# A change to a kernel

A Trainium2 kernel in raw Bass. Each change is traced through the code before it is run; then its result is given, and at the end why.

## The inputs

The reference program's inputs, by name, type and shape:

~~~text
x: float32 [8, 112, 512]
ctx_2048: float32 [8, 375, 512]
L0_attn_W_K: float32 [16, 128, 512]
L0_attn_W_Q: float32 [16, 128, 512]
L0_attn_W_V: float32 [16, 128, 512]
L0_attn_W_O: float32 [512, 2048]
L0_xattn_Wq: float32 [512, 512]
L0_xattn_Wk: float32 [512, 512]
L0_xattn_Wv: float32 [512, 512]
L0_ffn_gate_w: float32 [8, 512]
L0_ffn_expert_gate: float32 [8, 352, 512]
L0_ffn_expert_up: float32 [8, 352, 512]
L0_ffn_expert_down: float32 [8, 512, 352]
L0_ffn_shared_gate: float32 [704, 512]
L0_ffn_shared_up: float32 [704, 512]
L0_ffn_shared_down: float32 [512, 704]
~~~

## The kernel

This version passes the check below. Parts that the changes do not touch are left out, as marked.

~~~python
from contextlib import ExitStack
import concourse.bass as bass
from concourse import mybir
F32 = mybir.dt.float32
F32R = mybir.dt.float32r
U32 = mybir.dt.uint32
ALU = mybir.AluOpType
ACT = mybir.ActivationFunctionType
X = mybir.AxisListType.X
NB, T, D, NT = 8, 112, 512, 896
HT = NT // 2
KC = 4
NH, DH = 16, 128
M, MC, MS = 375, 3, 125
XH = 16
VW = 34
NE, NI = 8, 352
NS = 6
BS = 256
NBLK = (2 * NT + NE * (BS - 1)) // BS
IC = ((0, 128), (128, 128), (256, 96))
WE = KC * 2 * NI + 3 * D
class Queue:
    def __init__(self, name, sem):
        self.name, self.sem, self.n, self.ops, self.met = name, sem, 0, [], {}
    def needs(self, *tokens):
        for t in tokens:
            if t is None:
                continue
            if isinstance(t, list):
                self.needs(*t)
                continue
            key, sem, value = t
            if self.met.get(key, 0) < value:
                self.met[key] = value
                self.ops.append(("wait", sem, value))
    def __call__(self, fn, *tokens, inc=True):
        self.needs(*tokens)
        if inc:
            self.n += 1
            self.ops.append(("do", fn, self.sem))
            return (self.name, self.sem, self.n)
        self.ops.append(("do", fn, None))
        return None
    def load(self, fn, lane, *tokens):
        self.needs(*tokens)
        lane[2] += 16
        self.ops.append(("dma", fn, lane[1]))
        return (lane[0], lane[1], lane[2])
    def last(self):
        return (self.name, self.sem, self.n) if self.n else None
    def play(self, eng):
        for kind, a, b in self.ops:
            if kind == "wait":
                eng.wait_ge(a, b)
            elif kind == "dma":
                a(eng).then_inc(b, 16)
            elif b is None:
                a(eng)
            else:
                a(eng).then_inc(b, 1)
def decoder_layer(nc, x_d, ctx_d, wqk_d, wv_d, wo_d, wqx_d, wkv_d, gw_d, moe_d, wexp_d, ident_d, mask_d, cst_d,
                  out_d):
    stack = ExitStack()
    with stack:
        place = [nc.sbuf_base + 63 & ~63]
        top = nc.sbuf_usable_end & ~31
        def sb(name, shape, dt):
            n = 4
            for s in shape[1:]:
                n *= s
            t = nc.alloc_sbuf_tensor_at(name, shape, dt, offset=place[0])
            place[0] += n + 31 & ~31
            assert place[0] <= top, (name, place[0], top)
            return t
        banks = [stack.enter_context(nc.psum_tensor(f"bank{i}", [128, 512], F32)) for i in range(8)]
        def queue(name):
            return Queue(name, stack.enter_context(nc.semaphore("q_" + name)))
        pe, act, dve, pool, sp = (queue(n) for n in ("pe", "act", "dve", "pool", "sp"))
        def lane(name):
            return [name, stack.enter_context(nc.semaphore("d_" + name)), 0]
        def mm(out, w, m, start, stop, *needs, inc=False):
            return pe(lambda e: e.matmul(out, w, m, start=start, stop=stop), *needs, inc=inc)
        def mm3(out, w, m, first, last, *needs, inc=False):
            mm(out, w[0], m[0], first, False, *needs)
            mm(out, w[1], m[0], False, False)
            return mm(out, w[0], m[1], False, last, inc=inc)
        def tr(out, in_, idn, *needs, inc=False):
            return pe(lambda e: e.transpose(out, in_, idn), *needs, inc=inc)
        def copy_act(out, in_, *needs):
            return act(lambda e: e.activation(out, in_, ACT.Copy), *needs)
        def copy_dve(out, in_, *needs):
            return dve(lambda e: e.tensor_copy(out, in_), *needs)
        def tt(q, out, a, b, op, *needs):
            return q(lambda e: e.tensor_tensor(out, a, b, op), *needs)
        def split(out, src, *needs, lo=None):
            th = copy_act(out[0], src, *needs)
            return tt(lo or dve, out[1], src, out[0].bitcast(F32), ALU.subtract, th)
        def pair(name, shape):
            return sb(name + "_hi", shape, F32R), sb(name + "_lo", shape, F32R)
        def at(p, *idx):
            return p[0].__getitem__(idx), p[1].__getitem__(idx)
        ident = sb("ident", [128, 128], F32)
        xs = sb("xs", [T, NB, D], F32)
# ... lines 105 to 107 left out
        ve = sb("ve", [128, NB], F32)
        rstd = sb("rstd", [128, NB], F32)
# ... lines 110 to 117 left out
        slots_d = nc.dram_tensor("slots", (NBLK * BS, D), F32).ap()
        y_d = nc.dram_tensor("slots_out", (NBLK * BS, D), F32).ap()
        act(lambda e: e.preload_act_table_set("natural_log_exp_and_others"), inc=False)
        def rsqrt_start(y, v, t, *free):
            t = act(lambda e: e.activation(y, v, ACT.Ln), t, *free)
            return act(lambda e: e.activation(y, y, ACT.Exp, scale=-0.5), t)
        def rsqrt_end(y, v, tmp, t, *free):
            t = dve(lambda e: e.scalar_tensor_tensor(tmp, y, -0.5, y, ALU.mult, ALU.mult), t, *free)
            t = tt(dve, tmp, tmp, v, ALU.mult, t)
            return dve(lambda e: e.scalar_tensor_tensor(y, tmp, 1.5, y, ALU.add, ALU.mult), t)
        rt_free = [None, None]
        n_rt = [0]
        xn_use = [2]
        xn_free = [None, None]
        n_xn = [0]
        def ln_stats(rows, j, R, *needs):
            t = dve(lambda e: e.bn_stats(st[0:R, j, :], rows), *needs)
            t = dve(lambda e: e.bn_aggr(mv[0:R, j, :], st[0:R, j, :]), t)
            return dve(lambda e: e.tensor_scalar(ve[0:R, j:j + 1], mv[0:R, j, 1:2], 1e-5, None, ALU.add), t)
        def ln_scale(rows, j, R, t_rstd):
            i, r = n_xn[0] % xn_use[0], n_rt[0] % 2
            n_xn[0] += 1
            n_rt[0] += 1
            t = rt_free[r] = rsqrt_end(rstd[0:R, j:j + 1], ve[0:R, j:j + 1], rt[r][0:R, 0:1], t_rstd, rt_free[r])
            return i, dve(lambda e: e.tensor_scalar(xn[i][0:R, :], rows, mv[0:R, j, 0:1], rstd[0:R, j:j + 1],
                                                    ALU.subtract, ALU.mult), t, xn_free[i])
        def ln_turn(i, t, R, bank, free, x_free, at0):
            for k in range(KC):
                tp = tr(bank[:, k * R:(k + 1) * R], xn[i][0:R, k * 128:(k + 1) * 128], ident[0:R, 0:R],
                        t, t_id, free, inc=k == KC - 1)
            xn_free[i] = tp
            to = at(xT, slice(None), slice(None), slice(at0, at0 + R))
            src = bank[:, 0:KC * R].rearrange("p (k t) -> p k t", k=KC)
            return to, src, copy_act(to[0], src, tp, x_free)
        def ln_rest(to, src, t):
            return tt(dve, to[1], src, to[0].bitcast(F32), ALU.subtract, t)
        NA = 7
        xa = sb("xa", [128, NA, D], F32)
        mask = sb("mask", [T, T], F32)
        xn.append(sb("xn1", [128, D], F32))
        place_f = place[0]
        wqk_f = [sb(f"wqk_f{i}", [128, KC, 256], F32) for i in range(2)]
# ... lines 160 to 181 left out
        wkv = pair("wkv", [128, KC, 2, D])
        l_x = [lane(f"x{i}") for i in range(NA)]
        l_c, l_m = lane("ident"), lane("mask")
        l_wqk = [lane("wqk0"), lane("wqk1")]
        l_wv, l_wo, l_wx, l_wq, l_g, l_z = (lane(n) for n in ("wv", "wo", "wx", "wq", "g", "z"))
        wqk_stage = [None, None]
        wv_stage = wo_stage = None
        PJ, SB_, TB = banks[0:4], banks[4:6], banks[6:8]
        pj_free, s_free, tb_free = [None] * 4, [None] * 2, [None] * 2
        n_pj = [0]
        def pj_next():
            i = n_pj[0] % 4
            n_pj[0] += 1
            return i
        ISQ = 1.0 / float(DH) ** 0.5
        def prep_wqk(h, free):
            i = h % 2
            t = sp.load(lambda e: e.dma_start(wqk_f[i][:, :, :], wqk_d[h]), l_wqk[i], wqk_stage[i])
            t = split(at(wqk[i], slice(None)), wqk_f[i][:, :, :], t, free, lo=pool)
            wqk_stage[i] = t
            return t
        def prep_wv(p, free):
            nonlocal wv_stage
            t = sp.load(lambda e: e.dma_start(wv_f[:, :, :], wv_d[p]), l_wv, wv_stage)
            wv_stage = split(at(wv, slice(None)), wv_f[:, :, :], t, free, lo=pool)
            return wv_stage
        def prep_wo(p, free):
            nonlocal wo_stage
            t = sp.load(lambda e: e.dma_start(wo_f[:, :, :], wo_d[p]), l_wo, wo_stage)
            wo_stage = split(at(wo, slice(None)), wo_f[:, :, :], t, free, lo=pool)
            return wo_stage
        t_wqk = [None] * NH
        t_pj = [None] * NH
        t_qk = [None] * NH
        t_sc = [None] * NH
        t_x = []
        for j in range(4):
            t_x.append(sp.load(lambda e, j=j: e.dma_start(xa[:, j, :], x_d[j]), l_x[j]))
            if j == 0:
                t_id = sp.load(lambda e: e.dma_start(ident[:, :], ident_d), l_c)
        t_xT = [None] * NA
        t_rs = {}
        t_zt = pool(lambda e: e.memset(zt[:, :], 0.0))
        for j in range(4, NA):
            t_x.append(sp.load(lambda e, j=j: e.dma_start(xa[:, j, :], x_d[j]), l_x[j]))
        ln = {}
        for j in range(NA + 2):
            if j < NA:
                t = ln_stats(xa[:, j, :], j, 128, t_x[j])
                t_rs[j] = rsqrt_start(rstd[:, j:j + 1], ve[:, j:j + 1], t)
            if 1 <= j <= NA:
                i = j - 1
                ln[i] = ln_turn(*ln_scale(xa[:, i, :], i, 128, t_rs[i]), 128, TB[i % 2], tb_free[i % 2], None, 128 * i)
            if j >= 2:
                i = j - 2
                tb_free[i % 2] = t_xT[i] = ln_rest(*ln.pop(i))
            if j == 2:
                t_wqk[0] = prep_wqk(0, None)
        t_wvp = prep_wv(0, None)
        t_mask = sp.load(lambda e: e.dma_start(mask[:, :], mask_d), l_m)
        t_wqk[1] = prep_wqk(1, None)
        t_wop = prep_wo(0, None)
        def project_qk(h):
            w = wqk[h % 2]
            t_done = []
            for n in range(2):
                for j in range(2):
                    i = pj_next()
                    for k in range(KC):
                        t = mm3(PJ[i][:, 0:HT], at(w, slice(None), k, slice(j * 128, j * 128 + 128)),
                                at(xT, slice(None), k, slice(n * HT, n * HT + HT)), k == 0, k == KC - 1,
                                t_wqk[h], t_xT[3 * n + 3], pj_free[i], inc=k == KC - 1)
                    f = copy_act if j else copy_dve
                    pj_free[i] = f(qk[h % 2][:, j, n * HT:n * HT + HT], PJ[i][:, 0:HT], t, t_sc[h - 2] if h >= 2 else None)
                    t_done.append(pj_free[i])
            t_pj[h] = t
            t_qk[h] = t_done
        t_av = [None] * NH
        t_v = [None] * (NH // 2)
        def project_v(p):
            t_done = []
            for b in range(0, NB, 2):
                i = pj_next()
                for c in range(2):
                    for k in range(KC):
                        t = mm3(PJ[i][0:T, c * 256:c * 256 + 256],
                                at(xT, slice(None), k, slice((b + c) * T, (b + c + 1) * T)),
                                at(wv, slice(None), k, slice(None)), k == 0, k == KC - 1,
                                t_wvp, t_xT, pj_free[i], inc=k == KC - 1)
                f = copy_act if b % 4 else copy_dve
                pj_free[i] = f(vv[p % 2][:, b:b + 2, :], PJ[i][0:T, :].rearrange("p (c n) -> p c n", c=2), t,
                               t_av[2 * p - 3] if p >= 2 else None)
                t_done.append(pj_free[i])
            t_v[p] = t_done
            return t
# ... lines 277 to 296 left out
        def normalise(h):
            for g in range(2):
                t = dve(lambda e, g=g: e.reciprocal(rc[g][:, :], rs[g][:, :]), t_sm[g])
                t_pn[g] = tt(dve, pp[g][:, :, :], pp[g][:, :, :],
                             rc[g][:, :].unsqueeze(2).to_broadcast([T, 4, T]), ALU.mult, t)
        t_pt = [None, None]
        def transpose_p(h):
            for g in range(2):
                for c in range(4):
                    t = tr(TB[g][0:T, c * T:(c + 1) * T], pp[g][:, c, :], ident[0:T, 0:T], t_pn[g], tb_free[g],
                           inc=c == 3)
                t_pt_pe[g] = t
                f = copy_act if g else copy_dve
                tb_free[g] = t_pt[g] = f(pt[g][:, :], TB[g][0:T, 0:4 * T], t, t_av[h - 1] if h else None)
        t_wo_pe = None
        t_z = None
        def weighted_v(h):
            nonlocal t_z
            o = (h % 2) * 128
            t_done = [t_z]
            for g in range(2):
                i = pj_next()
                for c in range(4):
                    t = mm(PJ[i][:, c * T:(c + 1) * T], vv[h // 2 % 2][:, 4 * g + c, o:o + 128],
                           pt[g][:, c * T:(c + 1) * T], True, True, t_pt[g], t_v[h // 2], pj_free[i], inc=c == 3)
                pj_free[i] = split(at(zT, slice(None), h % 2, slice(g * HT, g * HT + HT)), PJ[i][:, 0:HT], t, t_wo_pe)
            t_av[h] = t
            t_z = pj_free[i]
        t_res = list(t_x)
        def project_o(p):
            nonlocal t_wo_pe
            for j in range(NA):
                i = pj_next()
                for c in range(2):
                    t = mm3(PJ[i][:, :], at(zT, slice(None), c, slice(j * 128, (j + 1) * 128)),
                            at(wo, slice(None), c, slice(None)), c == 0, c == 1, t_z, t_wop, pj_free[i], inc=c == 1)
                pj_free[i] = t_res[j] = tt(dve, xa[:, j, :], xa[:, j, :], PJ[i][:, :], ALU.add, t, t_res[j])
            t_wo_pe = t
        t_wkv = []
        def prep_wkv(k, stage):
            t = sp.load(lambda e: e.dma_start(wv_f[:, :, :].rearrange("p a n -> p (a n)"),
                                              wkv_d[:, k * 1024:(k + 1) * 1024]), l_wx, stage)
            t_wkv.append(split(at(wkv, slice(None), k), wv_f[:, :, :].rearrange("p (a b) n -> p a (b n)", a=2),
                               t, lo=pool))
        l_cx = [lane("cx0"), lane("cx1")]
        t_ctx = {}
        project_qk(0)
        t_vpe = project_v(0)
        scores(0)
        normalise(0)
        for h in range(NH):
            if h + 1 < NH:
                project_qk(h + 1)
            if h + 2 < NH:
                t_wqk[h + 2] = prep_wqk(h + 2, t_pj[h])
            if h % 2 == 0 and h + 2 < NH:
                t_wvp = prep_wv(h // 2 + 1, t_vpe)
            if h == 4:
                t_clear = sp.load(lambda e: e.dma_start(
                    slots_d.rearrange("(p r) (c d) -> p (r c) d", p=128, d=128),
                    zt[:, :].unsqueeze(1).to_broadcast([128, NBLK * BS // 32, 128])), l_z, t_zt)
            if h >= 13:
                prep_wkv(h - 13, t_wkv[-1] if t_wkv else wv_stage)
            transpose_p(h)
            if h + 1 < NH:
                scores(h + 1)
            weighted_v(h)
            if h + 1 < NH:
                normalise(h + 1)
            if h == NH - 2:
                t_wqx = sp.load(lambda e: e.dma_start(wqx_f[:, :, :].rearrange("p a n -> p (a n)"), wqx_d), l_wq, wqk_stage)
            if h == NH - 1:
                prep_wkv(3, t_wkv[-1])
                for m in range(2):
                    f = wo_f[:, :, :].rearrange("p a n -> p (a n)")[:, m * 512:m * 512 + 500]
                    t = sp.load(lambda e, f=f, m=m: e.dma_start(f, ctx_d[0, m].rearrange("p a n -> p (a n)")),
                                l_cx[m], wo_stage)
                    t_ctx[0, m] = split(at(ctx[m], slice(None)), f.rearrange("p (a n) -> p a n", a=KC), t, lo=pool)
                t_wqx = split([w[:, :, :] for w in wqx], wqx_f[:, :, :], t_wqx, t_pj[NH - 1], lo=pool)
            if h % 2:
                if h + 1 < NH:
                    t_vpe = project_v(h // 2 + 1)
                project_o(h // 2)
                if h + 1 < NH:
                    t_wop = prep_wo(h // 2 + 1, t_wo_pe)
        l_r = [lane(f"r{b}") for b in range(NB)]
        t_rows = []
        for b in range(NB):
            r = 0
            while r < T:
                j, p = (b * T + r) // 128, (b * T + r) % 128
                n = min(T - r, 128 - p)
                t = sp.load(lambda e, b=b, r=r, j=j, p=p, n=n: e.dma_start(xs[r:r + n, b, :], xa[p:p + n, j, :]),
                            l_r[b], t_res[j])
                r += n
            t_rows.append(t)
        done_a = [q.last() for q in (pe, act, dve, pool)]
        xn_use[0] = 1
        NU = 2 * NB
        place[0] = start_p
        def sbl(name, shape, dt):
            n = 4
            for s in shape[1:]:
                n *= s
            n = n + 31 & ~31
            for region in regions:
                if region[0] + n <= region[1]:
                    t = nc.alloc_sbuf_tensor_at(name, shape, dt, offset=region[0])
                    region[0] += n
                    return t
            raise AssertionError((name, regions))
        regions = [[base, base + NA * D * 4]]
        ep = []
        for i in range(4):
            ep.append((sbl(f"ep{i}_hi", [MS, 4 * T], F32R), sbl(f"ep{i}_lo", [MS, 4 * T], F32R)))
        regions = [[base + NA * D * 4, place_f], [place_w + 2 * KC * D * 4, end_a], [place_f, place_w], [start_p, top - 32768]]
        def pairl(name, shape):
            return sbl(name + "_hi", shape, F32R), sbl(name + "_lo", shape, F32R)
        kT = [sbl(f"kT{i}", [128, 8, M], F32R) for i in range(2)]
        qT = [sbl(f"qT{i}", [128, 8, 2, T], F32R) for i in range(2)]
        vb = [sbl(f"vb{i}", [MS, MC, XH, VW], F32R) for i in range(2)]
        kk = [sbl(f"kk{i}", [MS, XH, 4, 16], F32R) for i in range(2)]
        ctx += [pairl(f"ctx{i}", [128, KC, MS]) for i in (2, 3)]
        ctx_f = [sbl(f"ctx_f{i}", [128, KC, MS], F32) for i in range(2)]
        ee = [sbl(f"ee{i}", [MS, 4 * T], F32) for i in range(3)]
        ep += [pairl(f"ep{i}", [MS, 4 * T]) for i in (4, 5)]
        oo = [sbl(f"oo{i}", [VW, 4 * T], F32) for i in range(2)]
        kn = [sbl(f"kn{i}", [MS, 256], F32) for i in range(2)]
        ss = [sbl(f"ss{i}", [MS, XH], F32) for i in range(2)]
        rr = [sbl(f"rr{i}", [MS, XH], F32) for i in range(2)]
        rq = [sbl(f"rq{i}", [MS, XH], F32) for i in range(2)]
        zz = sbl("zz", [T, 4, 16], F32)
        zc = sbl("zc", [T, 4], F32)
        gw_f = sbl("gw_f", [128, KC, NE], F32)
        gw = pairl("gw", [128, KC, NE])
        lT = [sbl(f"lT{i}", [NE, T], F32) for i in range(2)]
        lg = sbl("lg", [T, NB, NE], F32)
        t_one = None
        t_eps = pool(lambda e: e.memset(epsc[:, 0:1], 1e-6), done_a)
        for i in range(2):
            pool(lambda e, i=i: e.memset(vb[i][:, :, :, 32:33].bitcast(F32), 1.0), done_a)
            t_one = pool(lambda e, i=i: e.memset(vb[i][:, :, :, 33:34].bitcast(F32), 0.0), done_a)
        t_zero = [dve(lambda e, i=i: e.memset(qT[i][:, :, :, :].bitcast(F32), 0.0), done_a) for i in range(2)]
        KB, SX, AB, TX = banks[0:2], banks[2:5], banks[5], banks[6:8]
        kb_free, sx_free, tx_free = pj_free[0:2], [pj_free[2], pj_free[3], s_free[0]], list(tb_free)
        ab_free = s_free[1]
        n_kb, n_sx, n_tx, n_ep = [0], [0], [0], [0]
        def turn(c, n):
            i = c[0] % n
            c[0] += 1
            return i
        ctx_stage = [done_a, done_a]
        ctx_use = [None, None, done_a, done_a]
        def load_ctx(b, m):
            n = b * MC + m
            if b >= NB:
                return
            i, j = n % 2, n % 4
            t = sp.load(lambda e: e.dma_start(ctx_f[i][:, :, :], ctx_d[b, m]), l_cx[i], ctx_stage[i])
            ctx_stage[i] = t_ctx[b, m] = split(at(ctx[j], slice(None)), ctx_f[i][:, :, :], t, ctx_use[j], lo=pool)
        vb_free, kT_free, qT_free = [done_a] * 2, [done_a] * 2, [done_a] * 2
        kn_free, kk_free = [done_a] * 2, [done_a] * 2
        t_kT, t_qT, t_vb = [None] * NU, [None] * NU, [None] * NU
        rows = {}
        n_row = [0]
        kx = "q"
        def rows_pe(u, m):
            b, hf = u // 2, u % 2
            i, r = turn(n_kb, 2), turn(n_row, 2)
            if m == kx:
# ... lines 467 to 470 left out
                t_q_pe[b] = t
                rows[u, m] = [i, r, T, t]
            else:
                j = (b * MC + m) % 4
# ... lines 475 to 478 left out
                ctx_use[j] = t
                rows[u, m] = [i, r, MS, t]
        def rows_square(u, m):
            i, r, R, t = rows[u, m]
            src = KB[i][0:R, 0:256]
            t_s = act(lambda e: e.activation(kn[r][0:R, :], src, ACT.Square), t, kn_free[r])
            t_v = t_s
            if m != kx:
                t_v = copy_act(vb[u % 2][:, m, :, 0:16], KB[i][0:MS, 256:512].rearrange("p (h d) -> p h d", d=16), t,
                               vb_free[u % 2], t_one)
            rows[u, m] += [t_s, t_v]
        def rows_sum(u, m):
            i, r, R, t, t_s, t_v = rows[u, m]
            t = dve(lambda e: e.tensor_reduce(ss[r][0:R, :], kn[r][0:R, :].rearrange("p (h d) -> p h d", d=16),
                                              X, ALU.add), t_s, kn_free[r])
            rows[u, m][3] = t
            if m != kx:
                vh, vl = vb[u % 2][:, m, :, 0:16], vb[u % 2][:, m, :, 16:32]
                t_vb[u] = tt(dve, vl, KB[i][0:MS, 256:512].rearrange("p (h d) -> p h d", d=16), vh.bitcast(F32),
                             ALU.subtract, t_v, vb_free[u % 2])
        def rows_root(u, m):
            i, r, R, t = rows[u, m][0:4]
            t = act(lambda e: e.activation(rr[r][0:R, :], ss[r][0:R, :], ACT.Ln, scale=1.0 / 16, bias=epsc[0:R, 0:1]),
                    t, t_eps)
            rows[u, m][3] = act(lambda e: e.activation(rr[r][0:R, :], rr[r][0:R, :], ACT.Exp, scale=-0.5), t)
        def rows_finish(u, m):
            i, r, R, t, t_s, t_v = rows[u, m]
            y, tmp, v = rr[r][0:R, :], rq[r][0:R, :], ss[r][0:R, :]
            t = dve(lambda e: e.scalar_tensor_tensor(tmp, y, -1.0 / 32, y, ALU.mult, ALU.mult), t)
            t = dve(lambda e: e.scalar_tensor_tensor(tmp, v, 16e-6, tmp, ALU.add, ALU.mult), t)
            t = dve(lambda e: e.scalar_tensor_tensor(y, tmp, 1.5, y, ALU.add, ALU.mult), t)
            t = tt(dve, kn[r][0:R, :].rearrange("p (h d) -> p h d", d=16),
                   KB[i][0:R, 0:256].rearrange("p (h d) -> p h d", d=16),
                   rr[r][0:R, :].unsqueeze(2).to_broadcast([R, XH, 16]), ALU.mult, t, t_s, t_v, kn_free[r])
            kb_free[i] = t
            row = kn[r][0:R, :].rearrange("p (h d) -> p h d", d=16)
            twice = row.unsqueeze(2).to_broadcast([R, XH, 2, 16])
            o = kk[r][0:R, :, :, :]
            if m == kx:
                hi, lo, first = o[:, :, 0:2, :], o[:, :, 2:4, :], o[:, :, 0, :]
            else:
                o = o.rearrange("p h (a c) d -> p h a c d", c=2)
                hi, lo, first = o[:, :, :, 0, :], o[:, :, :, 1, :], kk[r][0:R, :, 0, :]
            t = copy_dve(hi, twice, t, kk_free[r])
            first2 = first.bitcast(F32).unsqueeze(2).to_broadcast([R, XH, 2, 16])
            kn_free[r] = rows[u, m][3] = tt(pool, lo, twice, first2, ALU.subtract, t)
        def rows_turn(u, m):
            i, r, R, t = rows.pop((u, m))[0:4]
            s = kk[r][0:R, :, :, :].bitcast(F32).rearrange("p (g h) a d -> p g (h a d)", h=2)
            for c in range(2):
                i = turn(n_tx, 2)
                for g in range(4):
                    tp = tr(TX[i][:, g * R:(g + 1) * R], s[:, 4 * c + g, :], ident[0:R, 0:R], t, tx_free[i], inc=g == 3)
                src = TX[i][:, 0:4 * R].rearrange("p (g t) -> p g t", g=4)
                if m == kx:
                    for o in range(2):
                        tx_free[i] = copy_act(qT[u % 2][64 * o:64 * o + 64, 4 * c:4 * c + 4, o, :],
                                              src[64 * o:64 * o + 64], tp, qT_free[u % 2], t_zero)
                    t_qT[u] = tx_free[i]
                else:
                    tx_free[i] = copy_act(kT[u % 2][:, 4 * c:4 * c + 4, m * MS:(m + 1) * MS], src, tp, kT_free[u % 2])
                    t_kT[u] = tx_free[i]
            kk_free[r] = tp
        ee_free, ep_free = [done_a] * 3, [done_a + t_rows] * 6
        oo_free = [done_a] * 2
        probs = {}
        outs = {}
        n_ee = [0]
        n_oo = [0]
        LO_POOL = (0, 1)
        def score_pe(u, q):
            for m in range(MC):
                i = turn(n_sx, 3)
                for c in range(2):
                    t = mm(SX[i][0:MS, c * 2 * T:(c + 1) * 2 * T], kT[u % 2][:, 2 * q + c, m * MS:(m + 1) * MS],
                           qT[u % 2][:, 2 * q + c, :, :], True, True, t_kT[u], t_qT[u], sx_free[i], inc=c == 1)
                if m == MC - 1 and q == 3:
                    kT_free[u % 2] = qT_free[u % 2] = t
                e = turn(n_ee, 3)
                t = act(lambda en, e=e, i=i: en.activation(ee[e][:, :], SX[i][0:MS, 0:4 * T], ACT.Exp, scale=0.25),
                        t, ee_free[e])
                sx_free[i] = t
                probs[u, q, m] = (e, t)
        def score_split(u, q):
            for m in range(MC):
                e, t = probs[u, q, m]
                p = turn(n_ep, 6)
                t = copy_dve(ep[p][0][:, :], ee[e][:, :], t, ep_free[p])
                t = tt(pool if m in LO_POOL else dve, ep[p][1][:, :], ee[e][:, :], ep[p][0][:, :].bitcast(F32),
                       ALU.subtract, t, ep_free[p])
                ee_free[e] = t
                probs[u, q, m] = (p, t)
# ... lines 571 to 583 left out
        def value_copy(u, q):
            nonlocal ab_free
            i = turn(n_oo, 2)
            ab_free = copy_act(oo[i][:, :], AB[0:VW, 0:4 * T], outs[u, q], oo_free[i])
            outs[u, q] = (i, ab_free)
        t_zz = done_a
        t_row2 = list(t_rows)
        def out_pe(u, q):
            i, t = outs.pop((u, q))
            j = turn(n_sx, 3)
            for c in range(4):
                tp = tr(SX[j][0:T, c * VW:(c + 1) * VW], oo[i][:, c * T:(c + 1) * T], ident[0:VW, 0:VW], t,
                        sx_free[j], inc=c == 3)
            oo_free[i] = tp
            outs[u, q] = (j, tp)
        def out_add(u, q):
            nonlocal t_zz
            b, hf = u // 2, u % 2
            j, tp = outs.pop((u, q))
            o = SX[j][0:T, 0:4 * VW].rearrange("p (c w) -> p c w", w=VW)
            t0 = dve(lambda e: e.reciprocal(zc[:, :], o[:, :, 32]), tp, t_zz)
            t1 = dve(lambda e: e.tensor_reduce(zz[:, :, :], o[:, :, 0:32].rearrange("p c (a d) -> p c d a", a=2),
                                               X, ALU.add), tp, t_zz)
            sx_free[j] = t1
            t = tt(dve, zz[:, :, :], zz[:, :, :], zc[:, :].unsqueeze(2).to_broadcast([T, 4, 16]), ALU.mult, t0, t1)
            n = (hf * XH + 4 * q) * 16
            t_zz = t_row2[b] = tt(dve, xs[:, b, n:n + 64].rearrange("p (c d) -> p c d", d=16),
                                  xs[:, b, n:n + 64].rearrange("p (c d) -> p c d", d=16), zz[:, :, :], ALU.add,
                                  t, t_row2[b], t_ln[b])
        t_ln = [None] * NB
        t_xT2, t_xT3 = [None] * NB, [None] * NB
        t_q_pe = [None] * NB
        t_lT, t_lg = [done_a] * 2, [None] * NB
        t_n2, t_n3 = {}, {}
        def second_norm(b, part):
            if part == 0:
                t_n2[b] = ln_stats(xs[:, b, :], b, T, t_rows[b], t_xa)
            elif part == 1:
                t_n2[b] = rsqrt_start(rstd[0:T, b:b + 1], ve[0:T, b:b + 1], t_n2[b])
            elif part == 2:
                t_n2[b] = ln_scale(xs[:, b, :], b, T, t_n2[b])
                t_ln[b] = t_n2[b][1]
            elif part == 3:
                j = turn(n_tx, 2)
                t_n2[b] = (j,) + ln_turn(*t_n2[b], T, TX[j], tx_free[j], done_a, b * T)
            else:
                j, *rest = t_n2[b]
                tx_free[j] = t_xT2[b] = ln_rest(*rest)
        def third_norm(b, part):
            if part == 0:
                t_n3[b] = ln_stats(xs[:, b, :], b, T, t_row2[b])
            elif part == 1:
                t_n3[b] = rsqrt_start(rstd[0:T, b:b + 1], ve[0:T, b:b + 1], t_n3[b])
            elif part == 2:
                t_n3[b] = ln_scale(xs[:, b, :], b, T, t_n3[b])
            elif part == 3:
                j = turn(n_tx, 2)
                t_n3[b] = (j,) + ln_turn(*t_n3[b], T, TX[j], tx_free[j], t_q_pe[b], b * T)
            else:
                j, *rest = t_n3[b]
                tx_free[j] = t_xT3[b] = ln_rest(*rest)
        def gate(b, part):
            i = b % 2
            j = turn(n_tx, 2)
            if part == 5:
                for k in range(KC):
                    t = mm3(TX[j][0:NE, 0:T], at(gw, slice(None), k, slice(None)),
                            at(xT, slice(None), k, slice(b * T, (b + 1) * T)), k == 0, k == KC - 1,
                            t_xT3[b], t_gw, tx_free[j], inc=k == KC - 1)
                tx_free[j] = t_lg[b] = copy_act(lT[i][:, :], TX[j][0:NE, 0:T], t, t_lT[i])
            else:
                t = t_lT[i] = tr(TX[j][0:T, 0:NE], lT[i][:, :], ident[0:NE, 0:NE], t_lg[b], tx_free[j], inc=True)
                tx_free[j] = t_lg[b] = copy_dve(lg[:, b, :], TX[j][0:T, 0:NE], t, done_a)
        def step(new, mid, old, quad, nxt, prev, norm, first):
            def project():
                if new:
                    rows_pe(*new)
            boundary = nxt and nxt[1] == 0
            if first:
                project()
            if old:
                rows_turn(*old)
            if mid:
                rows_sum(*mid)
                rows_root(*mid)
            if norm and norm[2] == 1:
                norm[0](*norm[1:])
            if boundary and not first:
                project()
            if nxt:
                score_pe(*nxt)
            if mid:
                rows_finish(*mid)
            if norm and norm[2] == 3:
                norm[0](*norm[1:])
                norm[0](norm[1], 4)
            if nxt:
                score_split(*nxt)
            if not boundary and not first:
                project()
            if prev:
                out_pe(*prev)
                out_add(*prev)
            if norm and norm[2] in (0, 1):
                norm[0](norm[1], 2 * norm[2])
            if norm and norm[2] > 4:
                norm[0](*norm[1:])
            if quad:
                value_pe(*quad)
            if new:
                rows_square(*new)
                u, m = new
                if u % 2 and m in (0, 1):
                    load_ctx(u // 2 + 1, m + 1)
                if u % 2 and m == 2:
                    load_ctx(u // 2 + 2, 0)
            if quad:
                value_copy(*quad)
        t_xa = t_xT[NA - 1]
        load_ctx(0, 2)
        load_ctx(1, 0)
        t_gw = sp.load(lambda e: e.dma_start(gw_f[:, :, :], gw_d), l_g, done_a)
        t_gw = split(at(gw, slice(None)), gw_f[:, :, :], t_gw, done_a, lo=pool)
        items = [(0, 0), (0, 1), (0, 2), (0, kx)]
        items += [(u, m) for u in range(1, NU) for m in (kx, 0, 1, 2)] + [None] * 8
        quads = [(u, q) for u in range(NU) for q in range(4)] + [None]
        norms = {}
        for b in range(NB):
            for i, part in enumerate((0, 1, 3)):
                norms[8 * b - 1 + i] = (second_norm, b + 1, part) if b + 1 < NB else None
                norms[8 * b + 10 + i] = (third_norm, b, part)
            norms[8 * b + 13] = (gate, b, 5)
            norms[8 * b + 14] = (gate, b, 6)
        for part in range(5):
            second_norm(0, part)
        def over(name, shape, dt, offset):
            n = 4
            for d in shape[1:]:
                n *= d
            assert offset % 32 == 0 and offset + n <= top, (name, offset, n, top)
            return nc.alloc_sbuf_tensor_at(name, shape, dt, offset=offset)
        SC = KC * 256 + D
        o = top - 32768
        F = [None, over("F1", [128, WE], F32, o)]
        sf = [over(f"sf{i}", [128, SC], F32, o + i * SC * 4) for i in range(2)]
        o += WE * 4
        S0 = [over(f"S0{n}", [128, SC], F32R, o + i * SC * 4) for i, n in enumerate(("hi", "lo"))]
        S1 = [over(f"S1{n}", [128, SC], F32R, place_w + i * SC * 4) for i, n in enumerate(("hi", "lo"))]
        assert o + 2 * SC * 4 <= top and SC <= KC * D
        ring = [[S0, S1], [S0]]
        l_sf = [lane("sf0"), lane("sf1")]
        sf_free, slot_free = [None, None], [None, None, None]
        t_sf, t_we = {}, {}
        def chunk_load(n, c, *needs):
            i = c % 2
            t_sf[n, c] = sp.load(lambda e: e.dma_start(sf[i][:, :], moe_d[c]), l_sf[i], sf_free[i], *needs)
        def chunk_split(n, c, m, *needs):
            i, j = c % 2, c % 3
            w = ring[n][j]
            t = copy_act(w[0][:, :], sf[i][:, :], t_sf[n, c], slot_free[j], *needs)
            tb = tt(dve, w[1][:, m:], sf[i][:, m:], w[0][:, m:].bitcast(F32), ALU.subtract, t)
            if m:
                t = tt(pool, w[1][:, 0:m], sf[i][:, 0:m], w[0][:, 0:m].bitcast(F32), ALU.subtract, t)
            sf_free[i] = t_we[n, c] = [t, tb]
        LEAD = 6
        for s in range(-LEAD, 4 * NU):
            n = s + LEAD
            if s == 4 * NU - 5:
                slot_free[:2] = sf_free[:] = [pe.last()] * 2
                chunk_load(0, 0)
                chunk_load(0, 1)
            if s >= 4 * NU - 3 and s < 4 * NU - 1:
                chunk_split(0, s - 4 * NU + 3, 1024)
            step(items[n], items[n - 1] if n else None, items[n - 2] if n > 1 else None, quads[s] if s >= 0 else None,
                 quads[s + 1] if s >= -1 else None, quads[s - 1] if s >= 1 else None, norms.get(s), s < 0)
        place[0] = base
        xg = [sb(f"xg{i}", [128, 2, D], F32) for i in range(2)]
        xgT = pair("xgT", [128, KC, BS])
        E, EW = [None, None], [None, None]
        for i in (1, 0):
            EW[i] = place[0]
            E[i] = pair(f"E{i}", [128, WE])
        F[0] = sb("F0", [128, WE], F32)
        o = place_w + 2 * SC * 4
        assert EW[1] <= place_w and o + 2 * SC * 4 <= EW[0]
        ring[0].append([over(f"S2{n}", [128, SC], F32R, o + i * SC * 4) for i, n in enumerate(("hi", "lo"))])
        for k in range(2):
            ring[1].append([over(f"S{k + 3}{n}", [128, SC], F32R, EW[0] + (2 * k + i) * SC * 4)
                            for i, n in enumerate(("hi", "lo"))])
        sg = [sb(f"sg{i}", [128, HT], F32) for i in range(2)]
        hh = [sb(f"hh{i}", [128, HT], F32) for i in range(2)]
        o = place[0]
# ... lines 776 to 784 left out
        assert place[0] <= top - 32768
        l_F = [lane("F0"), lane("F1")]
        l_xg = [lane("xg0"), lane("xg1")]
        l_yg, l_yo = [lane(f"yg{i}") for i in range(8)], [lane(f"yo{i}") for i in range(4)]
        l_out, l_tab = lane("out"), lane("tab")
        GU, AC = [banks[0], banks[1], banks[6], banks[7]], banks[2:6]
        gu_free = kb_free + tx_free
# ... lines 792 to 798 left out
        def up_pe(n, c, parts=(0, 1)):
            w = ring[n][c % 3]
            for a in parts:
                g = turn(n_gu, 4)
                for k in range(KC):
                    o = k * 256 + a * 128
                    t = mm3(GU[g][:, 0:HT], at(w, slice(None), slice(o, o + 128)),
                            at(xT, slice(None), k, slice(n * HT, n * HT + HT)), k == 0, k == KC - 1,
                            t_we[n, c], t_xT3[4 * n:4 * n + 4], gu_free[g], inc=k == KC - 1)
                t_up[n, c, a] = (g, t)
        def up_act(n, c):
            (g, tg), (u, tu) = t_up.pop((n, c, 0)), t_up.pop((n, c, 1))
            j = c % 2
            t = act(lambda e: e.activation(sg[j][:, :], GU[g][:, 0:HT], ACT.Silu), tg, sg_free[j])
            gu_free[g] = t
            t = tt(dve, hh[j][:, :], sg[j][:, :], GU[u][:, 0:HT], ALU.mult, t, tu, hh_free[j])
            gu_free[u] = sg_free[j] = t
            hh_free[j] = t_hs[n, c] = split(at(hs[j], slice(None), slice(None)), hh[j][:, :], t, hs_free[j])
        def down(n, c):
            w = ring[n][c % 3]
            j = c % 2
            for b in range(4):
                t = mm3(AC[b][0:T, :], at(hs[j], slice(None), slice(b * T, (b + 1) * T)),
                        at(w, slice(None), slice(1024, 1536)), c == 0, c == NS - 1, t_hs[n, c], ac_free[b], inc=True)
                if c == NS - 1:
                    t_ac[4 * n + b] = t
            hs_free[j] = slot_free[c % 3] = t
# ... lines 826 to 838 left out
        gate(NB - 1, 6)
        done_b = [q.last() for q in (pe, act, dve, pool)]
        ac_free = [done_b] * 4
        slot_free[2] = done_b
        hs_free = [done_b] * 2
        sg_free, hh_free = [done_b] * 2, [done_b] * 2
        t_tab = sp.load(lambda e: e.dma_start(tab[:, 0:T], cst_d[:, 0:T]), l_tab, done_b)
        t_tab = sp.load(lambda e: e.dma_start(tab[:, 2 * T:], cst_d[:, T:]), l_tab, done_b)
        t_ones = pool(lambda e: e.memset(tab[:, T:2 * T], 1.0), done_b)
        t_c0 = pool(lambda e: e.memset(small["cum"][:, 0:NE], 0.0), done_b)
        chunk_load(0, 2)
        up_act(0, 0)
        chunk_split(0, 2, 1024)
        def m3(name):
            return small[name][:, 0:64].rearrange("p (b e) -> p b e", e=NE)
        def v(name):
            return small[name][:, 0:8]
        def each(ap):
            return ap.unsqueeze(2).to_broadcast([T, NB, NE])
        def reduce(out, in_, op, *needs):
            return dve(lambda e: e.tensor_reduce(out, in_, X, op), *needs)
# ... lines 860 to 864 left out
        t = reduce(v("mx"), lg[:, :, :], ALU.max, t_lg, done_b)
        t = tt(dve, pr, lg[:, :, :], each(v("mx")), ALU.subtract, t)
        t = act(lambda e: e.activation(pr, pr, ACT.Exp), t)
        t = reduce(v("mx"), pr, ALU.add, t)
        t = dve(lambda e: e.reciprocal(v("mx"), v("mx")), t)
        t_p = tt(dve, pr, pr, each(v("mx")), ALU.mult, t)
        def largest(src, m, k, t):
            t = t_m = reduce(m, src, ALU.max, t)
            t = tt(dve, eq, src, each(m), ALU.is_equal, t)
            t = tt(dve, eq, eq, rev, ALU.mult, t, t_tab)
            t = reduce(v("f"), eq, ALU.max, t)
            return t_m, tt(dve, oh[k], each(v("f")), rev, ALU.is_equal, t)
# ... lines 877 to 887 left out
        R = turn(n_gu, 4)
# ... lines 889 to 907 left out
        t_le = reduce(small["fs"][0:1, 0:NBLK], le, ALU.add, t_le)
        t_eid = dve(lambda e: e.tensor_scalar(eid[:, :], small["fs"][0:1, 0:NBLK], float(NE - 1), None, ALU.min), t_le)
        t = tt(dve, v("cb"), v("cb"), v("n"), ALU.subtract, t, t_le)
        t = dve(lambda e: e.scalar_tensor_tensor(p2, small["cb"][:, 0:8].unsqueeze(1).to_broadcast([T, NB, NE]),
                                                 float(BS), GU[R][0:T, 0:64].rearrange("p (b e) -> p b e", e=NE),
# ... lines 913 to 915 left out
        for k in range(2):
            ts = tt(dve, sc if k else eq, oh[k], p2, ALU.mult, t)
            t_slot.append(reduce(small["fs"][:, 8 * k:8 * k + 8], sc if k else eq, ALU.add, ts, t_eid))
        t_slot = copy_dve(slot[:, :, :], small["fs"][:, :].rearrange("p (k b) -> p k b", k=2), t_slot)
        yb = [yg[i][0:T, :] for i in range(4)] + [xg[i // 2][0:T, i % 2, :] for i in range(4)]
        t_scatter = []
        t_rowsx = None
        for b in range(NB):
            t = dve(lambda e, b=b: e.tensor_scalar(yb[b], xs[:, b, :], mv[0:T, b, 0:1], rstd[0:T, b:b + 1],
                                                   ALU.subtract, ALU.mult), done_b)
            t_rowsx = t
            for k in range(2):
                ts = pool.load(lambda e, b=b, k=k: e.indirect_dma_start(
                    slots_d, bass.IndirectOffsetOnAxis(ap=slot[:, k, b:b + 1], axis=0), yb[b], None),
                    l_yg[b], t, t_slot, t_clear)
            t_scatter.append(ts)
        F_free = [done_b, None]
        E_free = [done_b, None]
        t_F, t_E = {}, {}
        PIECE = (0, 940, 1880, KC * 2 * NI, WE)
        def expert_load(j):
            def go(e):
                r = e.value_load(eid[0:1, j:j + 1], min_val=0, max_val=NE - 1)
                return e.dma_start(F[j % 2][:, :], wexp_d[bass.DynSlice(r, 1), :, :].rearrange("o p n -> (o p) n"))
            if j < NBLK:
                t_F[j] = sp.load(go, l_F[j % 2], t_eid, F_free[j % 2])
                t_E[j] = []
        def expert_split(j, p):
            if j >= NBLK:
                return
            i = j % 2
            z = slice(PIECE[p], PIECE[p + 1])
            t = copy_act(E[i][0][:, z], F[i][:, z], t_F[j], E_free[i])
            t_E[j].append(tt(pool if p % 2 else dve, E[i][1][:, z], F[i][:, z], E[i][0][:, z].bitcast(F32),
                             ALU.subtract, t))
            if p == 3:
                F_free[i] = list(t_E[j])
# ... lines 953 to 956 left out
        def rows_load(j):
            if j < NBLK:
                t_xg[j] = sp.load(lambda e: e.dma_start(
                    xg[j % 2][:, :, :], slots_d[j * BS:(j + 1) * BS, :].rearrange("(c p) d -> p c d", p=128)),
                    l_xg[j % 2], t_scatter, xg_free[j % 2])
# ... lines 962 to 1065 left out
        def gather(n):
            b, k = back[n]
            i = n % 8
            t_back[n] = pool.load(lambda e: e.indirect_dma_start(
                yb[i], None, y_d, bass.IndirectOffsetOnAxis(ap=slot[:, k, b:b + 1], axis=0)),
                l_yg[i], t_wrote, yb_free[i])
        t_end = []
        def add_back(n):
            b, k = back[n]
            i = n % 8
            yb_free[i] = t_xs[b] = dve(lambda e: e.scalar_tensor_tensor(
                xs[:, b, :], yb[i], w01[:, k, b:b + 1], xs[:, b, :], ALU.mult, ALU.add),
                t_back[n], t_xs[b], t_w01, t_rowsx)
            if k and b < 4:
                t_end.append(sp.load(lambda e: e.dma_start(out_d[b], xs[:, b, :]), l_out, t_xs[b]))
# ... lines 1081 to 1109 left out
def kernel(x, ctx_2048, L0_attn_W_K, L0_attn_W_Q, L0_attn_W_V, L0_attn_W_O, L0_xattn_Wq, L0_xattn_Wk, L0_xattn_Wv,
# ... lines 1111 to 1115 left out
    def c(a):
        return np.ascontiguousarray(a)
    def inner(a):
        a = np.asarray(a)
        a = np.swapaxes(a, -1, -2)
        a = a.reshape(a.shape[:-2] + (KC, 128, a.shape[-1]))
        return np.swapaxes(a, -2, -3)
# ... lines 1123 to 1146 left out
    cst = np.concatenate([np.triu(np.ones((T, T)), 1), np.tile(row, (T, 1))], axis=1).astype(np.float32)
# ... lines 1148 to 1155 left out
    args = [nc.dram_tensor(k, a.shape, mybir.dt.from_np(a.dtype), kind="ExternalInput").ap() for k, a in arrays.items()]
    out = nc.dram_tensor("out", (NB, T, D), F32, kind="ExternalOutput").ap()
# ... lines 1158 to 1161 left out
~~~

## The check

Each version is built for the chip and then run in the instruction-level simulator with its race detector on. The run must end, and the outputs must be finite and agree with the reference within bounds. A version can fail by a data race, a semaphore race, a deadlock, NaN or inf, wrong values, a read of memory that it has not written, or a refusal by the build. The simulator fills memory that was never written with NaN and refuses most reads of bytes that still belong to an earlier tile.

## Change 1, to the kernel above

~~~diff
--- before.py
+++ after.py
@@ -323,6 +323,18 @@
             t_av[h] = t
             t_z = pj_free[i]
         t_res = list(t_x)
+        l_r = [lane(f"r{b}") for b in range(NB)]
+        t_rows = []
+        t_n2 = {}
+        def batch_rows(b):
+            r = 0
+            while r < T:
+                j, p = (b * T + r) // 128, (b * T + r) % 128
+                n = min(T - r, 128 - p)
+                t = sp.load(lambda e, r=r, j=j, p=p, n=n: e.dma_start(xs[r:r + n, b, :], xa[p:p + n, j, :]),
+                            l_r[b], t_res[j])
+                r += n
+            t_rows.append(t)
         def project_o(p):
             nonlocal t_wo_pe
             for j in range(NA):
@@ -331,7 +343,18 @@
                     t = mm3(PJ[i][:, :], at(zT, slice(None), c, slice(j * 128, (j + 1) * 128)),
                             at(wo, slice(None), c, slice(None)), c == 0, c == 1, t_z, t_wop, pj_free[i], inc=c == 1)
                 pj_free[i] = t_res[j] = tt(dve, xa[:, j, :], xa[:, j, :], PJ[i][:, :], ALU.add, t, t_res[j])
+                if p == NH // 2 - 1:
+                    last_rows(j)
             t_wo_pe = t
+        def last_rows(j):
+            for b in range(NB):
+                if ((b + 1) * T - 1) // 128 == j:
+                    batch_rows(b)
+            if j == 3:
+                t_n2[0] = ln_stats(xs[:, 0, :], 0, T, t_rows[0], t_xT[NA - 1])
+                t_n2[0] = rsqrt_start(rstd[0:T, 0:1], ve[0:T, 0:1], t_n2[0])
+            if j == 5:
+                t_n2[0] = ln_scale(xs[:, 0, :], 0, T, t_n2[0])
         t_wkv = []
         def prep_wkv(k, stage):
             t = sp.load(lambda e: e.dma_start(wv_f[:, :, :].rearrange("p a n -> p (a n)"),
@@ -379,17 +402,6 @@
                 project_o(h // 2)
                 if h + 1 < NH:
                     t_wop = prep_wo(h // 2 + 1, t_wo_pe)
-        l_r = [lane(f"r{b}") for b in range(NB)]
-        t_rows = []
-        for b in range(NB):
-            r = 0
-            while r < T:
-                j, p = (b * T + r) // 128, (b * T + r) % 128
-                n = min(T - r, 128 - p)
-                t = sp.load(lambda e, b=b, r=r, j=j, p=p, n=n: e.dma_start(xs[r:r + n, b, :], xa[p:p + n, j, :]),
-                            l_r[b], t_res[j])
-                r += n
-            t_rows.append(t)
         done_a = [q.last() for q in (pe, act, dve, pool)]
         xn_use[0] = 1
         NU = 2 * NB
@@ -436,7 +448,7 @@
         for i in range(2):
             pool(lambda e, i=i: e.memset(vb[i][:, :, :, 32:33].bitcast(F32), 1.0), done_a)
             t_one = pool(lambda e, i=i: e.memset(vb[i][:, :, :, 33:34].bitcast(F32), 0.0), done_a)
-        t_zero = [dve(lambda e, i=i: e.memset(qT[i][:, :, :, :].bitcast(F32), 0.0), done_a) for i in range(2)]
+        t_zero = []
         KB, SX, AB, TX = banks[0:2], banks[2:5], banks[5], banks[6:8]
         kb_free, sx_free, tx_free = pj_free[0:2], [pj_free[2], pj_free[3], s_free[0]], list(tb_free)
         ab_free = s_free[1]
@@ -501,7 +513,7 @@
             t = act(lambda e: e.activation(rr[r][0:R, :], ss[r][0:R, :], ACT.Ln, scale=1.0 / 16, bias=epsc[0:R, 0:1]),
                     t, t_eps)
             rows[u, m][3] = act(lambda e: e.activation(rr[r][0:R, :], rr[r][0:R, :], ACT.Exp, scale=-0.5), t)
-        def rows_finish(u, m):
+        def rows_finish(u, m, lo=None):
             i, r, R, t, t_s, t_v = rows[u, m]
             y, tmp, v = rr[r][0:R, :], rq[r][0:R, :], ss[r][0:R, :]
             t = dve(lambda e: e.scalar_tensor_tensor(tmp, y, -1.0 / 32, y, ALU.mult, ALU.mult), t)
@@ -514,6 +526,7 @@
             row = kn[r][0:R, :].rearrange("p (h d) -> p h d", d=16)
             twice = row.unsqueeze(2).to_broadcast([R, XH, 2, 16])
             o = kk[r][0:R, :, :, :]
+            q_lo = lo or pool
             if m == kx:
                 hi, lo, first = o[:, :, 0:2, :], o[:, :, 2:4, :], o[:, :, 0, :]
             else:
@@ -521,7 +534,7 @@
                 hi, lo, first = o[:, :, :, 0, :], o[:, :, :, 1, :], kk[r][0:R, :, 0, :]
             t = copy_dve(hi, twice, t, kk_free[r])
             first2 = first.bitcast(F32).unsqueeze(2).to_broadcast([R, XH, 2, 16])
-            kn_free[r] = rows[u, m][3] = tt(pool, lo, twice, first2, ALU.subtract, t)
+            kn_free[r] = rows[u, m][3] = tt(q_lo, lo, twice, first2, ALU.subtract, t)
         def rows_turn(u, m):
             i, r, R, t = rows.pop((u, m))[0:4]
             s = kk[r][0:R, :, :, :].bitcast(F32).rearrange("p (g h) a d -> p g (h a d)", h=2)
@@ -614,7 +627,7 @@
         t_xT2, t_xT3 = [None] * NB, [None] * NB
         t_q_pe = [None] * NB
         t_lT, t_lg = [done_a] * 2, [None] * NB
-        t_n2, t_n3 = {}, {}
+        t_n3 = {}
         def second_norm(b, part):
             if part == 0:
                 t_n2[b] = ln_stats(xs[:, b, :], b, T, t_rows[b], t_xa)
@@ -661,18 +674,22 @@
             boundary = nxt and nxt[1] == 0
             if first:
                 project()
-            if old:
+            if old and not first:
                 rows_turn(*old)
             if mid:
                 rows_sum(*mid)
                 rows_root(*mid)
+            if mid and first:
+                rows_finish(*mid, lo=dve)
+            if old and first:
+                rows_turn(*old)
             if norm and norm[2] == 1:
                 norm[0](*norm[1:])
             if boundary and not first:
                 project()
             if nxt:
                 score_pe(*nxt)
-            if mid:
+            if mid and not first:
                 rows_finish(*mid)
             if norm and norm[2] == 3:
                 norm[0](*norm[1:])
@@ -714,8 +731,7 @@
                 norms[8 * b + 10 + i] = (third_norm, b, part)
             norms[8 * b + 13] = (gate, b, 5)
             norms[8 * b + 14] = (gate, b, 6)
-        for part in range(5):
-            second_norm(0, part)
+        t_ln[0] = t_n2[0][1]
         def over(name, shape, dt, offset):
             n = 4
             for d in shape[1:]:
@@ -754,6 +770,10 @@
                 chunk_load(0, 1)
             if s >= 4 * NU - 3 and s < 4 * NU - 1:
                 chunk_split(0, s - 4 * NU + 3, 1024)
+            if s == 2 - LEAD:
+                for part in (3, 4):
+                    second_norm(0, part)
+                t_zero += [pool(lambda e, i=i: e.memset(qT[i][:, :, :, :].bitcast(F32), 0.0), done_a) for i in range(2)]
             step(items[n], items[n - 1] if n else None, items[n - 2] if n > 1 else None, quads[s] if s >= 0 else None,
                  quads[s + 1] if s >= -1 else None, quads[s - 1] if s >= 1 else None, norms.get(s), s < 0)
         place[0] = base
~~~

### Trace

**Step 1. The hunks in order.**
- `l_r`, `t_rows`, `t_n2` and a new `batch_rows(b)` move ahead of `project_o`. They touch lanes `r0`..`r7`, `xs` and `xa`.
- `project_o` calls `last_rows(j)` when `p == 7`. `last_rows` issues row copies, then batch 0's `ln_stats` and `rsqrt_start` at j=3 and its `ln_scale` at j=5. It touches `st`, `mv`, `ve`, `rstd`, `rt` and `xn`.
- The old row-copy block, which stood just before `done_a`, is removed.
- `t_zero` starts empty. Two Pool memsets of `qT` are issued at s = 2-LEAD = -4.
- `rows_finish` takes a `lo` queue, named `q_lo` inside.
- `t_n2` is no longer reset.
- In `step`, with `first` true, `rows_finish(mid, dve)` runs before `rows_turn(old)`.
- The loop of five `second_norm(0, part)` calls becomes `t_ln[0] = t_n2[0][1]`, with parts 3 and 4 at s=-4.

**Step 2. Row copies.** Does each batch copy only finished rows, and is `t_rows` indexed correctly? `((b+1)*112-1)//128` gives 0,1,2,3,4,5,6,6 for b=0..7, so the appends come in batch order. Batch 1 starts at row 112: 16 rows from j=0, then 96 from j=1. Both wait on `t_res[j]`, which is assigned on the line before `last_rows(j)`. Batch 7 starts at row 784, j=6, p=16, and its 112 rows fit in one piece. The lambda leaves out `b=b`, but `b` is now a parameter of `batch_rows`, fixed for each call. Lane `r1` reaches 32, and its token carries 32. The Trainium skill's page "DMA: Bandwidth & Descriptors" says only the full count means landed data, and that full count is what is awaited.

**Step 3. Early statistics.** `ln_stats(xs[:, 0, :], 0, T, t_rows[0], t_xT[NA - 1])` rewrites `st`, `mv` and `ve` column 0. The first norm's readers of that column are DVE instructions before `t_xT[6]`, a DVE token, and it is awaited. `rsqrt_start` waits on the new `ve` token. Could DVE waiting for an SP copy close a cycle? The SP operations ahead of that copy wait only on tokens recorded earlier, and `t_res[0]` precedes the wait on DVE. No cycle follows from the printed lines.

**Step 4. Which `xn` does `ln_scale` take at j=5?** The line is `i, r = n_xn[0] % xn_use[0], n_rt[0] % 2`. The opening loop calls `ln_scale` for i=0..6, so `n_xn[0]` is 7. `xn_use = [2]` still holds, because `xn_use[0] = 1` stands after `done_a`, and `project_o(7)` has run before it. So i = 7 % 2 = 1, and batch 0's normalised rows go into `xn[1]`, the tensor `xn1`. In the old text the same call came after `xn_use[0] = 1` and took 7 % 1 = 0.

The write itself waits on `xn_free[1]`, the last PE transpose of `xn[1]`, so the write is sound. The lifetime afterwards is the open point.

**Step 5. What lies over `xn1` in the next part?** Allocation runs `xa` (7*512*4 = 14336 bytes), `mask` (112*4 = 448), `xn1` (2048), then `place_f = place[0]`. The definition of `base` is not printed; the region pair `[base, base + NA * D * 4]` matches `xa`. The next region, `[base + NA * D * 4, place_f]`, then holds `mask` and `xn1`, 2496 bytes, with `xn1` at 448..2496.

First fit by `sbl`:
- `kT` needs 12000, `qT` 7168, `vb` 6528 and `kk` 4096. None fits here.
- `ctx2_hi` needs 4*125*4 = 2000, rounded to 2016. It fits at 0..2016 and so covers bytes 448..2000 of `xn1`.
- `ctx2_lo` does not fit in the remaining 480 bytes. Later the 64-byte `ss`, `rr` and `rq` tensors do: `ss0` at 2016, `ss1` at 2080, and so on, all inside `xn1`.

**Step 6. Who writes these bytes, and when is `xn[1]` read?** The read is in `ln_turn`: `tr(bank[...], xn[i][0:R, k * 128:(k + 1) * 128], ...)` with i=1, issued at s=-4 by `second_norm(0, 3)`. Its waits are the `ln_scale` token, `t_id`, `tx_free` and `done_a`.

Two of the writers:
- `load_ctx(0, 2)`, before the loop: n=2, j=2, so `split(at(ctx[2], ...))` issues `copy_act` into `ctx2_hi`. It waits on its DMA and `ctx_use[2] = done_a`. `done_a` includes the `ln_scale` write but not the transposes, which are recorded later.
- `rows_sum(0, 0)` at s=-5 reduces into `ss[0]`, waiting on `t_s` and `kn_free[0]`, again not on the transposes.

**Step 7. Does any indirect wait order ACT's write against PE's read?** Before the transposes PE has `rows_pe(0, 0)` and `rows_pe(0, 1)`; their needs are partly left out. `t_ctx[0,0]` and `t_ctx[0,1]` come from the first part. The consumer of `t_ctx[0,2]` is `rows_pe(0, 2)`, inside `step` after `second_norm(0, 3)`. Nor does the ACT copy wait on a PE token past `done_a`. So writer and reader are unordered, as are `rows_sum`'s DVE write and the transposes. The architecture page of the Trainium skill calls unsynchronised concurrent access to the same memory a real hazard. If the copy lands first, the transposes read context data as normalised rows.

**Step 8. `t_zero`.** The list is extended in place at s=-4. The first q turn, `rows_turn(0, kx)`, comes at n=5, s=-1, and expands it then. Pool may write SBUF, so this closes.

**Step 9. Reordered `step`.** At n=2, `rows_finish(0,1)` writes `kk[1]` while `rows_turn(0,0)` reads `kk[0]`. At n=5, `rows_finish(1,kx)` uses r=0, freed by the turn of (0,2) at n=4, and the turn of (0,kx) reads r=1. `q_lo` keeps the queue apart from the local `lo` access pattern. `rows_pe(0,kx)` at s=-3 follows `t_xT2[0]`, set at s=-4. These hold.

**Step 10. Weighing.** The only fault found is the choice of `xn[1]` while two buffers are in use, with `ctx2_hi` and `ss0` allocated over it before its transposes read it. The missing order exists on every schedule, so a race detector should report it before wrong values are compared. Wrong values rank second. The unprinted definition of `base` is the remaining uncertainty. The forecast is a data race in SBUF between the ACT or DVE write and the PE transposes of `xn1`.

Verdict before the run: it fails with a data race (chance of passing: 4 in 100).

### Result

The version failed with a data race.

~~~text
RaceCondition: Single-core race (core 0)
WRITE(ctx2_hi_123) without proper synchronization with prior op READ(xn1_67) which is PE instruction #2309, but this WRITE is only synchronized with PE instructions through #2284.
Prior Instruction I-10201 :  PE Matmult wait:S[q_dve]>=374 out=[dt.float32@bank6_set:[[512, 128], [1, 112]]] in=[dt.float32@ident_49_set:[[128, 112], [1, 112]], dt.float32@xn1_67_set:[[512, 112], [1, 128]]] start_tensor_calc=True stop_tensor_calc=True is_transpose=True tile_size=(128, 128) tile_position=(0, 0) 
Current Instruction I-2076 : ACT Activation wait:S[q_pool]>=40 out=[dt.float32r@ctx2_hi_123_set:[[500, 128], [1, 500]]] in=[dt.float32@ctx_f0_127_set:[[500, 128], [1, 500]], 0, 1, 0] func=ActivationFunctionType.Copy  update:S[q_act]++1
~~~

## Trying a fix

Steps 4 to 7 found this: the ACT copy I-2076 into `ctx2_hi`, ordered after PE only through #2284, can overtake transpose #2309 of `xn1`. Batch 0 must take `xn[0]`; setting `xn_use[0]` to 1 before its `ln_scale` also clears `ss[0]` of the same overlap.

~~~diff
--- before.py
+++ after.py
@@ -355,4 +355,5 @@
                 t_n2[0] = rsqrt_start(rstd[0:T, 0:1], ve[0:T, 0:1], t_n2[0])
             if j == 5:
+                xn_use[0] = 1
                 t_n2[0] = ln_scale(xs[:, 0, :], 0, T, t_n2[0])
         t_wkv = []
~~~

Now 7 % 1 = 0 selects `xn[0]`, whose last opening transposes `xn_free[0]` covers; the second part already used it. Batch 1's scale comes at s=0, after the transposes at s=-4 renew that token. No bytes or semaphore counts are added. The risk is a hidden fault in the reordered `step` or the late `qT` memsets, or an unprinted overlay of `xn[0]` in the first part; a pass is likely. Chance of passing: 87 in 100.

The patched version passed the check.

By the printed index, batch 0's rows now go into `xn[0]`. Its placement is in left-out lines, so that nothing is laid over it while it is in use rests on the run, which reports no race; the patched version was not run on a chip. The patch cures the fault. It gives up the alternation only for this call, which keeps its early place and waits on `xn_free[0]`. The unprinted overlay in the forecast was a guess at left-out lines, and the run reports none. The reordered `step` and late memsets passed only together.

## Why change 1 failed

The rule, from the code and the runs: a wait on `done_a` orders a write into reused bytes only after the PE, ACT, DVE and Pool accesses recorded before `done_a` and what those had waited for; that wait does not cover a later read. Before the change, `xn_use[0] = 1` preceded batch 0's `ln_scale`, so no transpose recorded after `done_a` read the second buffer. The Trainium skill's architecture page calls unsynchronised concurrent access a real hazard; on a chip the transposes could read context data (not run).

The trace in hindsight. The forecast was right, and steps 4 to 7 decided it. Two statements are false, though neither changes the forecast. Step 3 calls all the first norm's readers of column 0 DVE instructions, but `rsqrt_start` reads `ve` on ACT (`e.activation(y, v, ACT.Ln)`); that read is ordered because the DVE's `rsqrt_end` waits on the ACT token before `t_xT[6]`. Step 6 lists `done_a` among the waits of the transposes, but in `ln_turn` it is `x_free`, which only the `copy_act` into `xT` awaits; the transposes wait on the `ln_scale` token, `t_id` and `tx_free`. The placement in step 5 rested on the unprinted `base`; the message confirms that `ctx2_hi` overlaps `xn1`. A further overlap, of `ss0` written by `rows_sum(0, 0)`, is likely but not in the message; the patched version lacks it, since `xn1` is no longer in use there. The patched version also bears out the conclusions of steps 2, 3, 8 and 9 in the simulator.

To carry over. When a call is moved ahead of a line that narrows a buffer ring, recompute the index it now picks, and check whether later allocations reuse that buffer under a token recorded before its last read, with no other wait that orders the new write after that read.
